# A change to a kernel

A Trainium2 kernel in raw Bass. Each change is traced through the code before it is run; then its result is given, and at the end why.

## The inputs

From the reference program:

~~~python
kernel_name = 'mk_seq_preln_d1_jaxref_r4_8f208d'
~~~

The reference program's inputs, by name, type and shape:

~~~text
L0_attn_x: float32 [2, 2048, 256]
L0_attn_W: float32 [256, 1024]
L0_attn_b: float32 [1024]
L0_attn_input_bias: float32 [256]
L0_attn_scale: float32 [256]
L0_ffn_ln_gamma: float32 [256]
L0_ffn_ln_beta: float32 [256]
L0_ffn_fc1_q: int32 [256, 1024]
L0_ffn_fc1_scales: float32 [2, 1024]
L0_ffn_fc1_bias: float32 [1024]
L0_ffn_fc2_q: int32 [1024, 256]
L0_ffn_fc2_scales: float32 [8, 256]
L0_ffn_fc2_bias: float32 [256]
~~~

## The kernel

This version passes the check below. Parts that the changes do not touch are left out, as marked.

~~~python
from contextlib import ExitStack
import concourse.bass as bass
from concourse import mybir
F32 = mybir.dt.float32
F32R = mybir.dt.float32r
I32 = mybir.dt.int32
ALU = mybir.AluOpType
ACT = mybir.ActivationFunctionType
P = 128
SEQS, STEPS, D = 2, 2048, 256
GATES, F = 4 * D, 1024
T = 512
TT = T // P
CHUNKS = SEQS * STEPS // T
KD = D // P
KF = F // P
GJ = GATES // P
CAP = 10.0
EPS_N, EPS_RMS, EPS_LN = 1e-6, 1e-8, 1e-5
ZERO_POINT = 128.0
GATE_ORDER = [0, 1, 2, 3, 6, 7, 4, 5]
I_TILES, F_TILES, Z_TILES, O_TILES = (0, 1), (2, 3), (4, 5), (6, 7)
COL_B, COL_IB, COL_GAMMA, COL_BETA, COL_B1 = 0, GJ, GJ + KD, GJ + 2 * KD, GJ + 3 * KD
COLS = COL_B1 + KF
XBUFS = 5
YBUFS = 4
TINY = 2.0 ** -60
IDLE_PASSES = 16
def at(c, per, k):
    return per * c + k
def exists(c):
    return 0 <= c < CHUNKS
def layer(nc, x, w_gates, cols, scale_row, fc1_q, fc1_scale_cols, fc2_q, fc2_scales, b2_row, out):
    x_view = x.rearrange("s (c t p) d -> s c p t d", t=TT, p=P)
    out_view = out.rearrange("s (c t p) d -> s c p t d", t=TT, p=P)
    with ExitStack() as ctx:
        def sb(name, shape, dt=F32):
            return ctx.enter_context(nc.sbuf_tensor(name, shape, dt))
        def ps(name, shape):
            return ctx.enter_context(nc.psum_tensor(name, shape, F32))
        def sem(name):
            return ctx.enter_context(nc.semaphore(name))
# ... lines 43 to 51 left out
        s1 = sb("s1", [P, KD, KF])
        tiny = sb("tiny", [P, KF])
        unit = sb("unit", [P, KF])
        per_unit = sb("per_unit", [P, KF])
        ratio = sb("ratio", [P, KF])
        share = sb("share", [P, KF])
# ... lines 58 to 75 left out
        y_hi = sb("y_hi", [P, KF, T], F32R)
        y_lo = sb("y_lo", [P, KF, T], F32R)
# ... lines 78 to 101 left out
        def z_bank(u):
            return z_ps[:, u].rearrange("p n d -> p (n d)")
        def gate_bank(c, j):
            if c == 1 and j in Z_TILES:
                return z_bank(j - Z_TILES[0])
            if c == 3 and j < 4:
                return mm_ps[:, 2 + j % 2]
            return mm_ps[:, (j + 2) % 4 if c == 2 or (c == 1 and j in O_TILES) else j % 4]
        def fc1_bank(c, j):
            if c == 0 and j in (4, 5):
                return z_bank(j - 4)
            return mm_ps[:, j % 4 if c > 0 else j % 6]
        def fc2_out(c, n):
            if c == CHUNKS - 1 and n == TT - 1:
                return mm_ps[:, 0, 0:D]
            return z_ps[:, n // 2, n % 2]
        def xt(c):
            return [y_hi[:, 0:KD], y_lo[:, 0:KD]] if c == 1 else [xt_hi[:], xt_lo[:]]
        ident_ready, half_ready, zeros_ready = sem("ident_ready"), sem("half_ready"), sem("zeros_ready")
        wg_in = [sem(f"wg_in{k}") for k in range(KD)]
        q1_in, q2_in, s1_in, s2_in, col_in, row_in, b2_in = (sem(n) for n in (
            "q1_in", "q2_in", "s1_in", "s2_in", "col_in", "row_in", "b2_in"))
        bias_ready, b2_halved, carry_zeroed = sem("bias_ready"), sem("b2_halved"), sem("carry_zeroed")
        wg_split_hi, wg_split_lo = sem("wg_split_hi"), sem("wg_split_lo")
        w1_scaled, w1_rounded, w1_ready = sem("w1_scaled"), sem("w1_rounded"), sem("w1_ready")
        unit_step, ratio_step, share_ready = sem("unit_step"), sem("ratio_step"), sem("share_ready")
        ratio_spread, share_spread, share_out = sem("ratio_spread"), sem("share_spread"), sem("share_out")
        w2_scaled, w2_rounded, w2_ready = (sem(n) for n in ("w2_scaled", "w2_rounded", "w2_ready"))
        w1_negated, w2_negated = sem("w1_negated"), sem("w2_negated")
        beta_w1, b1_ready = sem("beta_w1"), sem("b1_ready")
        x_half_landed = sem("x_half_landed")
        x_landed = [sem(f"x_landed{b}") for b in range(XBUFS)]
        out_landed = [sem(f"out_landed{u}") for u in range(2)]
        ln1_stat, ln1_r, xn_done = sem("ln1_stat"), sem("ln1_r"), sem("xn_done")
        xt_ready, xt_hi_done, xt_lo_done = sem("xt_ready"), sem("xt_hi_done"), sem("xt_lo_done")
        pre_done, gate_done = sem("pre_done"), sem("gate_done")
        i_ready, iz_ready = sem("i_ready"), sem("iz_ready")
        max_done, den_done, num_done, carried = (sem(n) for n in ("max_done", "den_done", "num_done", "carried"))
        denom_ready, recip_done = sem("denom_ready"), sem("recip_done")
        oc_ready = sem("oc_ready")
        newton_done, h_done, ht_ready = sem("newton_done"), sem("h_done"), sem("ht_ready")
        sq_done, ms_ready, rrms_ready = sem("sq_done"), sem("ms_ready"), sem("rrms_ready")
        hs_done, x1_done = sem("hs_done"), sem("x1_done")
        ln2_stat, ln2_r, g_done = sem("ln2_stat"), sem("ln2_r"), sem("g_done")
        base_r, base_done, biased = sem("base_r"), sem("base_done"), sem("biased")
        gt_ready, gt_hi_done, gt_lo_done = sem("gt_ready"), sem("gt_hi_done"), sem("gt_lo_done")
        fc1_done, silu_done = sem("fc1_done"), sem("silu_done")
        y_hi_done, y_lo_done = sem("y_hi_done"), sem("y_lo_done")
        fc2_done, final_done = sem("fc2_done"), sem("final_done")
        block = ctx.enter_context(nc.Block())
        @block.sync
        def _(sp):
            def load_x(c):
                if c >= XBUFS:
                    for u in range(2):
                        sp.wait_ge(out_landed[u], at(c - XBUFS, 16, 16))
                sp.dma_start(rows[:, c % XBUFS], x_view[c % SEQS, c // SEQS]).then_inc(x_landed[c % XBUFS], 16)
            sp.dma_start(rows[:, 0, 0:2], x_view[0, 0, :, 0:2]).then_inc(x_half_landed, 16)
            sp.dma_start(wg_raw[:, 0], w_gates[0:P, :]).then_inc(wg_in[0], 16)
            sp.dma_start(col[:], cols).then_inc(col_in, 16)
            load_x(1)
            load_x(2)
            sp.dma_start(q1[:], fc1_q.rearrange("(k p) f -> p k f", p=P)).then_inc(q1_in, 16)
            sp.dma_start(scale_bc[:], scale_row.partition_broadcast(P)).then_inc(row_in, 16)
            sp.dma_start(q2[:], fc2_q.rearrange("(k p) f -> p k f", p=P)).then_inc(q2_in, 16)
            sp.wait_ge(wg_split_lo, KD)
            sp.dma_start(s2, fc2_scales.partition_broadcast(P)).then_inc(s2_in, 16)
            sp.dma_start(b2_bc[:], b2_row.partition_broadcast(P)).then_inc(b2_in, 16)
            load_x(3)
            load_x(4)
            for c in range(CHUNKS):
                for u in range(2 if c < CHUNKS - 1 else 1):
                    sp.wait_ge(final_done, at(c, 2, u + 1))
                    sp.dma_start(out_view[c % SEQS, c // SEQS, :, 2 * u:2 * u + 2],
                                 rows[:, c % XBUFS, 2 * u:2 * u + 2]).then_inc(out_landed[u], 16)
                if exists(c + XBUFS):
                    load_x(c + XBUFS)
            c = CHUNKS - 1
            for n in range(2, TT):
                sp.wait_ge(final_done, at(c, 2, n))
                sp.dma_start(out_view[c % SEQS, c // SEQS, :, n], rows[:, c % XBUFS, n]).then_inc(out_landed[1], 16)
            sp.wait_ge(out_landed[0], 16 * CHUNKS)
            sp.wait_ge(out_landed[1], 16 * (CHUNKS + 1))
        @block.tensor
        def _(pe):
            def three_passes(dst, w_pair, w_at, a_pair, a_at, start, stop):
                (wh, wl), (ah, al) = w_pair, a_pair
                pe.matmul(dst, wh[w_at], ah[a_at], start=start, stop=False)
                pe.matmul(dst, wh[w_at], al[a_at], start=False, stop=False)
                return pe.matmul(dst, wl[w_at], ah[a_at], start=False, stop=stop)
            def gates(c, tiles):
                x_hi, x_lo = xt(c)
                for j in tiles:
# ... lines 195 to 202 left out
                    elif c == 3 and j < 4:
                        pe.wait_ge(silu_done, at(0, 8, j + 1))
                    elif c == 3 and j < 6:
                        pe.wait_ge(silu_done, at(0, 8, j + 3))
                    elif j >= 4:
                        pe.wait_ge(gate_done, at(c, 8, j - 3))
                    elif c >= 3:
                        pe.wait_ge(silu_done, at(c - 3, 8, j + 5))
                    elif c == 2 and j < 2:
                        pe.wait_ge(gate_done, at(1, 8, j + 3))
# ... lines 213 to 247 left out
            def fc1(c, tiles):
                for j in tiles:
                    if c == 0 and j in (4, 5):
                        pe.wait_ge(b1_ready, 2)
                    elif c == 0 and j >= 6:
                        pe.wait_ge(silu_done, at(0, 8, j - 5))
                    elif c == 0 and j < 2:
                        pe.wait_ge(gate_done, at(2, 8, j + 7))
                    elif c == 0:
                        pe.wait_ge(gate_done, at(3, 8, j - 1))
                    elif j >= 4:
                        pe.wait_ge(silu_done, at(c, 8, j - 3))
                    elif exists(c + 2):
                        pe.wait_ge(gate_done, at(c + 2, 8, j + 5))
                    else:
                        pe.wait_ge(silu_done, at(c - 1, 8, j + 5))
                    dst = fc1_bank(c, j)
                    f = slice(j * P, j * P + P)
# ... lines 266 to 277 left out
            def fc2(c, tiles):
                for n in tiles:
                    u = n // 2
                    if n % 2 == 0:
                        if c >= 1:
                            pe.wait_ge(final_done, at(c - 1, 2, u + 1))
                        elif n == 0:
                            pe.wait_ge(silu_done, at(0, 8, 6))
                            pe.wait_ge(w2_ready, 16)
                    for k in range(KF):
                        if n == 0:
                            pe.wait_ge(y_lo_done, at(c, 8, k + 1))
                        ins = three_passes(fc2_out(c, n), (y_hi, y_lo), (slice(None), k, slice(n * P, n * P + P)),
                                           (w2_hi, w2_lo), (slice(None), k), k == 0, k == KF - 1)
                    if n % 2 or (c == CHUNKS - 1 and n == 2):
                        ins.then_inc(fc2_done, 1)
            def fc2_both(c, half):
                for k in range(KF):
                    for u in range(2):
                        if half == 0 and k == 0:
                            pe.wait_ge(final_done, at(c - 1, 2, u + 1))
                        if half == 0 and u == 0:
                            pe.wait_ge(y_lo_done, at(c, 8, k + 1))
                        n = 2 * u + half
                        ins = three_passes(z_ps[:, u, half], (y_hi, y_lo), (slice(None), k, slice(n * P, n * P + P)),
                                           (w2_hi, w2_lo), (slice(None), k), k == 0, k == KF - 1)
                        if half and k == KF - 1:
                            ins.then_inc(fc2_done, 1)
            def x_turned(c):
                pe.wait_ge(xn_done, at(c, 4, 4))
                for k in range(KD):
                    if c in (1, 2):
                        pe.wait_ge(xt_lo_done, at(c - 1, 2, k + 1))
                    elif c == 3:
                        pe.wait_ge(hs_done, at(0, 4, 2 * k + 2))
                    elif c > 3:
                        pe.wait_ge(gt_lo_done, at(c - 3, 2, k + 1))
                    for n in range(TT):
                        ins = pe.transpose(t_ps[:, k, n * P:(n + 1) * P], xn[:, n, k * P:(k + 1) * P], ident[:])
                    ins.then_inc(xt_ready, 1)
            def g_turned(c):
                pe.wait_ge(g_done, at(c, 4, 4))
                for k in range(KD):
                    if c == 0:
                        pe.wait_ge(xt_lo_done, at(3, 2, k + 1))
                    else:
                        pe.wait_ge(hs_done, at(c, 4, 2 * k + 2))
                    for n in range(TT):
                        ins = pe.transpose(t_ps[:, k, n * P:(n + 1) * P], g[:, n, k * P:(k + 1) * P], ident[:])
                    ins.then_inc(gt_ready, 1)
# ... lines 328 to 340 left out
            def shifted_bias():
                pe.wait_ge(w1_scaled, KD)
                pe.wait_ge(gate_done, at(1, 8, 6))
                for j in range(KF):
                    for k in range(KD):
                        f = slice(j * P, (j + 1) * P)
                        ins = pe.matmul(z_ps[:, 0, 0, j:j + 1], w1_f[:, f] if k else w1_hi[:, 0, f].bitcast(F32),
                                        col[:, COL_BETA + k:COL_BETA + k + 1], start=(k == 0), stop=(k == KD - 1))
                ins.then_inc(beta_w1, 1)
            def idle_passes(count):
                for _ in range(count):
                    pe.matmul(mm_ps[:, 3], gt_hi[:, 0, 0:P], gt_hi[:, 0], start=True, stop=True)
            def spread(of, bank):
                for j in range(KF):
                    ins = pe.transpose(bank(j // 4)[:, j % 4 * P:j % 4 * P + P], of[:, j:j + 1].to_broadcast([P, P]),
                                       ident[:])
                return ins
            pe.wait_ge(zeros_ready, 1)
            idle_passes(IDLE_PASSES)
            pe.wait_ge(ident_ready, 2)
            pe.wait_ge(ratio_step, 2)
            spread(ratio, z_bank).then_inc(ratio_spread, 1)
            for n in range(TT):
                pe.wait_ge(xn_done, n + 1)
                for k in range(KD):
                    ins = pe.transpose(t_ps[:, k, n * P:(n + 1) * P], xn[:, n, k * P:(k + 1) * P], ident[:])
                    if n == TT - 1:
                        ins.then_inc(xt_ready, 1)
            pe.wait_ge(share_ready, 1)
            spread(share, lambda u: mm_ps[:, 2 + u]).then_inc(share_spread, 1)
            first_two_gates()
            gates(0, range(2, 5))
# ... lines 373 to 422 left out
        def _(act):
            def capped(c):
                return xn[:].rearrange("p t d -> p (t d)").rearrange("p (k m) -> p k m", m=T) if c == 3 else rec[c % 2][:, 1]
# ... lines 426 to 441 left out
            def exp_i(c):
                act.wait_ge(gate_done, at(c, 8, 2))
                act.activation(rec[c % 2][:, 1], capped(c), ACT.Exp, scale=CAP).then_inc(i_ready, 1)
            def reciprocal(c):
                r = rec[c % 2][:, 1]
                act.wait_ge(denom_ready, at(c, 1, 1))
                act.activation(r, rec[c % 2][:, 0], ACT.Ln).then_inc(recip_done, 1)
                act.wait_ge(recip_done, at(c, 2, 1))
                act.activation(r, r, ACT.Exp, scale=-1.0).then_inc(recip_done, 1)
            def x_normalised(c, tiles=range(TT)):
                act.wait_ge(ln1_r, at(c, 2, 2))
                act.wait_ge(xt_ready, at(c - 1, 2, 2))
                if c == 4:
                    act.wait_ge(i_ready, at(3, 1, 1))
                for n in tiles:
                    act.activation(xn[:, n], rows[:, c % XBUFS, n], ACT.Identity, bias=nr1[:, c % 2, n:n + 1],
                                   scale=r1[:, c % 2, n:n + 1]).then_inc(xn_done, 1)
            def x_high(c):
                if c == 2:
                    act.wait_ge(pre_done, at(0, 8, 8))
                elif c >= 3:
                    act.wait_ge(pre_done, at(c - 1, 8, 8))
                for k in range(KD):
                    act.wait_ge(xt_ready, at(c, 2, k + 1))
                    act.activation(xt(c)[0][:, k], t_ps[:, k], ACT.Copy).then_inc(xt_hi_done, 1)
            def g_high(c):
                for k in range(KD):
                    act.wait_ge(gt_ready, at(c, 2, k + 1))
                    act.activation(gt_hi[:, k], t_ps[:, k], ACT.Copy,
                                   scale=col[:, COL_GAMMA + k:COL_GAMMA + k + 1]).then_inc(gt_hi_done, 1)
            def square_sums(c):
                for n in range(TT):
                    if n % 2 == 0:
                        act.wait_ge(ht_ready, at(c, 2, n // 2 + 1))
                    act.activation(g[:, n], t_ps[:, n // 2, n % 2 * D:n % 2 * D + D], ACT.Square,
                                   accum_out=sumsq[:, c % 2, n:n + 1]).then_inc(sq_done, 1)
            def g_normalised(c):
                act.wait_ge(ln2_r, at(c, 2, 2))
                for n in range(TT):
                    act.activation(g[:, n], rows[:, c % XBUFS, n], ACT.Identity, bias=nr2[:, 1, n:n + 1],
                                   scale=r2[:, 1, n:n + 1]).then_inc(g_done, 1)
            def silu_alone(c, tiles):
                for j in tiles:
                    act.wait_ge(fc1_done, at(c, 8, j + 1))
                    if c >= 1 or j >= YBUFS:
                        act.wait_ge(y_lo_done, at(c, 8, j + 1 - YBUFS))
                    act.activation(y[:, j % YBUFS], fc1_bank(c, j), ACT.Silu, bias=b1_all[:, j:j + 1],
                                   scale=unit[:, j:j + 1]).then_inc(silu_done, 1)
            def silu(c, tiles):
                for j in tiles:
                    act.wait_ge(fc1_done, at(c, 8, j + 1))
                    if c >= 1 or j >= YBUFS:
                        act.wait_ge(y_lo_done, at(c, 8, j + 1 - YBUFS))
                    act.activation(y[:, j % YBUFS], fc1_bank(c, j), ACT.Silu, bias=b1_all[:, j:j + 1],
                                   scale=unit[:, j:j + 1]).then_inc(silu_done, 1)
                    act.wait_ge(silu_done, at(c, 8, j + 1))
                    act.activation(y_hi[:, j], y[:, j % YBUFS], ACT.Copy).then_inc(y_hi_done, 1)
            act.dma_start(rows[:, 0, 2:TT], x_view[0, 0, :, 2:TT]).then_inc(x_landed[0], 16)
            act.dma_start(wg_raw[:, 1], w_gates[P:2 * P, :]).then_inc(wg_in[1], 16)
            act.dma_start(s1[:], fc1_scale_cols).then_inc(s1_in, 16)
            act.preload_act_table_set("sigmoid_and_others")
            for k in range(KD):
                act.wait_ge(wg_in[k], 16)
                act.activation(wg_hi[:, k], wg_raw[:, k], ACT.Copy).then_inc(wg_split_hi, 1)
            x_high(0)
            act.wait_ge(share_spread, 1)
            for u in range(2):
                act.activation(share_bc[:, u * T:(u + 1) * T], mm_ps[:, 2 + u], ACT.Copy).then_inc(share_out, 1)
            act.wait_ge(bias_ready, 3)
            gates(0, I_TILES)
            act.preload_act_table_set("natural_log_exp_and_others")
            exp_i(0)
            act.preload_act_table_set("sigmoid_and_others")
            gates(0, F_TILES)
            x_high(1)
            gates(0, range(4, 7))
            act.wait_ge(w1_scaled, 1)
            act.activation(w1_hi[:, 1], w1_f, ACT.Copy).then_inc(w1_rounded, 1)
# ... lines 520 to 547 left out
            act.wait_ge(b1_ready, 2)
            silu(0, range(0, 4))
            silu_alone(0, range(4, KF))
            square_sums(1)
            act.preload_act_table_set("sigmoid_and_others")
# ... lines 553 to 559 left out
            act.preload_act_table_set("silu_and_others")
            silu(1, range(0, 2))
            x_high(4)
            silu(1, range(2, 5))
            square_sums(2)
            silu(1, range(5, KF))
            act.preload_act_table_set("sigmoid_and_others")
            for t in range(4, CHUNKS - 1):
                if t == 4:
                    gates(t, range(GJ))
# ... lines 570 to 573 left out
                    exp_i(t)
                else:
                    gates(t, range(0, 7))
                    x_normalised(t + 1)
# ... lines 578 to 583 left out
                x_high(t + 1)
                silu(t - 2, range(0, 2))
                square_sums(t - 1)
                silu(t - 2, range(2, KF))
                act.preload_act_table_set("sigmoid_and_others")
            gates(7, range(0, 6))
            act.preload_act_table_set("natural_log_exp_and_others")
            reciprocal(6)
            exp_i(7)
            act.preload_act_table_set("sigmoid_and_others")
            gates(7, range(6, GJ))
            g_high(5)
            act.preload_act_table_set("silu_and_others")
            square_sums(6)
            silu(5, range(KF))
            g_normalised(6)
            act.preload_act_table_set("natural_log_exp_and_others")
            reciprocal(7)
            g_high(6)
            act.preload_act_table_set("silu_and_others")
            silu(6, range(0, 2))
            square_sums(7)
            silu(6, range(2, KF))
            g_high(7)
            silu(7, range(KF))
        @block.vector
        def _(dve):
            def ln1_sums(c):
                b = c % XBUFS
                if c == 0:
                    dve.wait_ge(x_half_landed, 16)
                else:
                    dve.wait_ge(x_landed[b], at(c // XBUFS, 16, 16))
                for n in range(TT):
                    if c == 0 and n == 2:
                        dve.wait_ge(x_landed[0], 16)
                    dve.bn_stats(bn1[:, n], rows[:, b, n]).then_inc(ln1_stat, 1)
            def ln1_means(c):
                s = c % 2
                dve.wait_ge(ln1_stat, at(c, 10, TT))
                for n in range(TT):
                    dve.bn_aggr(mv1[:, n], bn1[:, n]).then_inc(ln1_stat, 1)
                dve.wait_ge(ln1_stat, at(c, 10, 2 * TT))
                if c >= 2:
                    dve.wait_ge(ln1_r, at(c - 2, 2, 2))
                dve.tensor_scalar(ve1[:, s], mv1[:, :, 1], EPS_LN, None, ALU.add).then_inc(ln1_stat, 1)
                dve.tensor_scalar(nm1[:, s], mv1[:, :, 0], -1.0, None, ALU.mult).then_inc(ln1_stat, 1)
            def ln1(c):
                ln1_sums(c)
                ln1_means(c)
            def x_normalised(c):
                dve.wait_ge(ln1_r, at(c, 2, 2))
                if c >= 1:
                    dve.wait_ge(xt_ready, at(c - 1, 2, 2))
                for n in range(TT):
                    dve.tensor_scalar(xn[:, n], rows[:, c % XBUFS, n], r1[:, c % 2, n:n + 1], nr1[:, c % 2, n:n + 1],
                                      ALU.mult, ALU.add).then_inc(xn_done, 1)
            def x_low(c):
                for k in range(KD):
                    dve.wait_ge(xt_hi_done, at(c, 2, k + 1))
                    dve.tensor_tensor(xt(c)[1][:, k], t_ps[:, k], xt(c)[0][:, k].bitcast(F32), ALU.subtract
                                      ).then_inc(xt_lo_done, 1)
            def g_low(c):
                for k in range(KD):
                    dve.wait_ge(gt_hi_done, at(c, 2, k + 1))
                    dve.scalar_tensor_tensor(out=gt_lo[:, k], in0=t_ps[:, k],
                                             scalar=col[:, COL_GAMMA + k:COL_GAMMA + k + 1],
                                             in1=gt_hi[:, k].bitcast(F32), op0=ALU.mult, op1=ALU.subtract
                                             ).then_inc(gt_lo_done, 1)
            def maximum(c, blocks):
                s = c % 2
                dve.wait_ge(i_ready, at(c, 1, 1))
                dve.wait_ge(gate_done, at(c, 8, 4))
                if c >= 2:
                    dve.wait_ge(ht_ready, at(c - 2, 2, 2))
                    dve.wait_ge(carried, at(c - 2, 2, 2))
                else:
                    dve.wait_ge(carry_zeroed, 2)
                for k in blocks:
                    dve.tensor_tensor_scan(rec[s][:, 0, k], f_gate[:, s, k], rec[s][:, 1, k], carry[:, s, 0, k:k + 1],
                                           ALU.mult, ALU.max).then_inc(max_done, 1)
            def denominators(c, blocks):
                s = c % 2
                dve.wait_ge(iz_ready, at(c, 1, 1))
                for k in blocks:
                    dve.tensor_tensor_scan(rec[s][:, 1, k], f_gate[:, s, k], rec[s][:, 1, k], carry[:, s, 1, k:k + 1],
                                           ALU.mult, ALU.add).then_inc(den_done, 1)
            def divisor(c):
                s = c % 2
                dve.wait_ge(max_done, at(c, 2, 2))
                dve.wait_ge(den_done, at(c, 2, 2))
                dve.tensor_copy(carry[:, s, 0:2], rec[s][:, 0:2, :, T - 1]).then_inc(carried, 1)
                dve.wait_ge(carried, at(c, 2, 1))
                dve.scalar_tensor_tensor(out=rec[s][:, 0], in0=rec[s][:, 0], scalar=EPS_N, in1=rec[s][:, 1],
                                         op0=ALU.mult, op1=ALU.add).then_inc(denom_ready, 1)
            def numerators(c, blocks=range(KD)):
                s = c % 2
                for k in blocks:
                    dve.tensor_tensor_scan(rec[s][:, 2, k], f_gate[:, s, k], rec[s][:, 2, k], carry[:, s, 2, k:k + 1],
                                           ALU.mult, ALU.add).then_inc(num_done, 1)
                if blocks[-1] < KD - 1:
                    return
                dve.wait_ge(num_done, at(c, 2, 2))
                dve.tensor_copy(carry[:, s, 2], rec[s][:, 2, :, T - 1]).then_inc(carried, 1)
            def input_times_z(c):
                r = rec[c % 2]
                dve.wait_ge(i_ready, at(c, 1, 1))
                dve.wait_ge(gate_done, at(c, 8, 6))
                dve.tensor_tensor(r[:, 2], r[:, 2], r[:, 1], ALU.mult).then_inc(iz_ready, 1)
            def o_times_c(c):
                oc = rec[c % 2][:, 2]
                dve.wait_ge(carried, at(c, 2, 2))
                dve.wait_ge(gate_done, at(c, 8, 8))
                dve.tensor_tensor(oc, oc, o_gate[:, c % 2], ALU.mult).then_inc(oc_ready, 1)
            def newton(c):
                d = rec[c % 2][:, 0]
                dve.wait_ge(recip_done, at(c, 2, 2))
                dve.tensor_tensor(d, d, rec[c % 2][:, 1], ALU.mult).then_inc(newton_done, 1)
            def refined(c):
                v = rec[c % 2][:, 1]
                dve.wait_ge(newton_done, at(c, 2, 1))
                dve.scalar_tensor_tensor(out=v, in0=rec[c % 2][:, 0], scalar=2.0, in1=v, op0=ALU.subtract,
                                         op1=ALU.mult, reverse0=True).then_inc(newton_done, 1)
            def h(c):
                dve.wait_ge(newton_done, at(c, 2, 2))
                dve.wait_ge(oc_ready, at(c, 1, 1))
                dve.tensor_tensor(rec[c % 2][:, 0], rec[c % 2][:, 1], rec[c % 2][:, 2], ALU.mult).then_inc(h_done, 1)
            def mean_square(c):
                dve.wait_ge(sq_done, at(c, 4, 4))
                dve.tensor_scalar(meansq[:, c % 2], sumsq[:, c % 2], 1.0 / D, EPS_RMS, ALU.mult, ALU.add
                                  ).then_inc(ms_ready, 1)
            def h_scaled(c):
                dve.wait_ge(rrms_ready, at(c, 1, 1))
                for n in range(TT):
                    dve.scalar_tensor_tensor(out=g[:, n], in0=t_ps[:, n // 2, n % 2 * D:n % 2 * D + D],
                                             scalar=rrms[:, c % 2, n:n + 1], in1=scale_bc[:],
                                             op0=ALU.mult, op1=ALU.mult).then_inc(hs_done, 1)
            def residual(c):
                b = c % XBUFS
                dve.wait_ge(hs_done, at(c, 4, 4))
                dve.wait_ge(xn_done, at(c, 4, 4))
                dve.tensor_tensor(rows[:, b], rows[:, b], g[:], ALU.add).then_inc(x1_done, 1)
            def ln2_sums(c):
                dve.wait_ge(x1_done, at(c, 1, 1))
                for n in range(TT):
                    dve.bn_stats(bn2[:, n], rows[:, c % XBUFS, n]).then_inc(ln2_stat, 1)
            def ln2(c):
                s = c % 2
                dve.wait_ge(ln2_stat, at(c, 11, TT))
                for n in range(TT):
                    dve.bn_aggr(mv2[:, n], bn2[:, n]).then_inc(ln2_stat, 1)
                dve.wait_ge(ln2_stat, at(c, 11, 2 * TT))
                if c >= 2:
                    dve.wait_ge(base_r, at(c - 2, 3, 3))
                dve.tensor_scalar(ve2[:, s, 1], mv2[:, :, 1], 1.0 + EPS_LN, EPS_LN * EPS_LN, ALU.mult, ALU.add
                                  ).then_inc(ln2_stat, 1)
                dve.tensor_scalar(nm2[:, s], mv2[:, :, 0], -1.0, None, ALU.mult).then_inc(ln2_stat, 1)
                dve.tensor_scalar(ve2[:, s, 0], mv2[:, :, 1], EPS_LN, None, ALU.add).then_inc(ln2_stat, 1)
            def y_low(c, tiles):
                for j in tiles:
                    dve.wait_ge(y_hi_done, at(c, 8, j + 1))
                    dve.tensor_tensor(y_lo[:, j], y[:, j % YBUFS], y_hi[:, j].bitcast(F32), ALU.subtract
                                      ).then_inc(y_lo_done, 1)
            def y_high(c, j):
                dve.wait_ge(silu_done, at(c, 8, j + 1))
                dve.tensor_copy(y_hi[:, j], y[:, j % YBUFS]).then_inc(y_hi_done, 1)
            def base_bias(c):
                b = c % XBUFS
                dve.wait_ge(b2_halved, 1)
                dve.wait_ge(base_done, at(c, 4, 4))
                dve.tensor_tensor(rows[:, b], rows[:, b], b2_bc[:].unsqueeze(1).to_broadcast([P, TT, D]), ALU.add
                                  ).then_inc(biased, 1)
            def last_final(n):
                b = (CHUNKS - 1) % XBUFS
                dve.wait_ge(fc2_done, at(CHUNKS - 1, 2, n))
                dve.wait_ge(biased, CHUNKS)
                dve.scalar_tensor_tensor(out=rows[:, b, n], in0=fc2_out(CHUNKS - 1, n), scalar=0.5, in1=rows[:, b, n],
                                         op0=ALU.mult, op1=ALU.add).then_inc(final_done, 1)
            def final(c, u):
                b = c % XBUFS
                dve.wait_ge(fc2_done, at(c, 2, u + 1))
                dve.wait_ge(biased, c + 1)
                dve.scalar_tensor_tensor(out=rows[:, b, 2 * u:2 * u + 2], in0=z_ps[:, u], scalar=0.5,
                                         in1=rows[:, b, 2 * u:2 * u + 2], op0=ALU.mult, op1=ALU.add
                                         ).then_inc(final_done, 1)
            dve.memset(gt_hi[:, 0].bitcast(F32), 0.0).then_inc(zeros_ready, 1)
            dve.memset(minus_half[:], -0.5).then_inc(half_ready, 1)
            dve.memset(carry[:, :, 0], 1.0).then_inc(carry_zeroed, 1)
            dve.memset(carry[:, :, 1:3], 0.0).then_inc(carry_zeroed, 1)
            ln1(0)
            dve.wait_ge(unit_step, 3)
            dve.reciprocal(per_unit[:], unit[:]).then_inc(ratio_step, 1)
            dve.wait_ge(ratio_step, 1)
            dve.tensor_tensor(ratio[:], s1[:, 1], per_unit[:], ALU.mult).then_inc(ratio_step, 1)
            x_normalised(0)
            for k in range(KD):
                dve.wait_ge(wg_split_hi, k + 1)
                dve.tensor_tensor(wg_lo[:, k], wg_raw[:, k], wg_hi[:, k].bitcast(F32), ALU.subtract
                                  ).then_inc(wg_split_lo, 1)
            x_low(0)
            dve.wait_ge(col_in, 16)
            dve.scalar_tensor_tensor(out=gate_bias[:, 0:2], in0=col[:, 0:2], scalar=1.0,
                                     in1=col[:, COL_IB:COL_IB + KD], op0=ALU.mult, op1=ALU.add).then_inc(bias_ready, 1)
            dve.tensor_scalar(gate_bias[:, 2:4], col[:, 2:4], -1.0, None, ALU.mult)
            dve.tensor_copy(gate_bias[:, 4:6], col[:, 6:8])
            dve.tensor_copy(gate_bias[:, 6:8], col[:, 4:6]).then_inc(bias_ready, 1)
            dve.wait_ge(bias_ready, 2)
            dve.tensor_scalar(gate_bias[:, 0:2], gate_bias[:, 0:2], 1.0 / CAP, None, ALU.mult).then_inc(bias_ready, 1)
            ln1(1)
            ln1(2)
            x_normalised(1)
            dve.wait_ge(q1_in, 16)
            dve.wait_ge(ratio_spread, 1)
            dve.scalar_tensor_tensor(out=w1_f, in0=q1[:, 1], scalar=-ZERO_POINT,
                                     in1=z_ps[:].rearrange("p u n d -> p (u n d)"),
                                     op0=ALU.add, op1=ALU.mult).then_inc(w1_scaled, 1)
            dve.wait_ge(share_out, 2)
            dve.scalar_tensor_tensor(out=w1_hi[:, 0], in0=q1[:, 0], scalar=-ZERO_POINT, in1=share_bc[:],
                                     op0=ALU.add, op1=ALU.mult).then_inc(w1_scaled, 1)
            maximum(0, range(KD))
            x_low(1)
            denominators(0, range(KD))
            divisor(0)
            numerators(0)
            newton(0)
            refined(0)
            x_low(2)
            o_times_c(0)
# ... lines 812 to 816 left out
            h_scaled(0)
            residual(0)
            ln2_sums(0)
            ln2(0)
            ln1_means(4)
# ... lines 822 to 824 left out
            dve.scalar_tensor_tensor(out=w2_f, in0=q2[:], scalar=-ZERO_POINT, in1=s2,
                                     op0=ALU.add, op1=ALU.mult).then_inc(w2_scaled, 1)
            maximum(1, range(KD))
            dve.wait_ge(beta_w1, 1)
            dve.tensor_tensor(b1_all[:], z_ps[:, 0, 0, 0:KF], unit[:], ALU.mult).then_inc(b1_ready, 1)
            dve.wait_ge(b1_ready, 1)
            dve.tensor_tensor(b1_all[:], b1_all[:], col[:, COL_B1:COL_B1 + KF], ALU.add).then_inc(b1_ready, 1)
            denominators(1, range(0, 1))
            g_low(0)
# ... lines 834 to 855 left out
            numerators(2, range(0, 1))
            g_low(1)
            numerators(2, range(1, KD))
            newton(2)
            o_times_c(2)
            refined(2)
            y_low(1, range(0, 1))
            h(2)
            y_low(1, range(1, 2))
            x_low(4)
            base_bias(0)
            y_low(1, range(2, 3))
            mean_square(2)
            y_low(1, range(3, 4))
            final(0, 0)
            h_scaled(2)
            y_low(1, range(4, 5))
            residual(2)
            y_low(1, range(5, 6))
            final(0, 1)
            ln2_sums(2)
            y_low(1, range(6, 7))
            ln2(2)
            y_low(1, range(7, KF))
            maximum(3, range(KD))
            for t in range(4, CHUNKS - 1):
                if t == 4:
# ... lines 883 to 886 left out
                    o_times_c(t - 1)
                    g_low(t - 2)
                    newton(t - 1)
                    refined(t - 1)
                    h(t - 1)
                    x_low(t + 1)
                    base_bias(t - 3)
                    final(t - 3, 0)
                    y_low(t - 2, range(0, 1))
                    input_times_z(t)
                    y_low(t - 2, range(1, 2))
                else:
                    y_low(t - 3, range(6, KF))
                    ln1(t + 1)
                    if t == 5:
                        maximum(t - 1, range(KD))
                    denominators(t - 1, range(KD))
                    divisor(t - 1)
                    numerators(t - 1)
                    o_times_c(t - 1)
                    base_bias(t - 3)
                    newton(t - 1)
                    refined(t - 1)
                    g_low(t - 2)
                    h(t - 1)
                    final(t - 3, 0)
                    input_times_z(t)
                    x_low(t + 1)
                    maximum(t, range(KD))
                    y_low(t - 2, range(0, 2))
                mean_square(t - 1)
                final(t - 3, 1)
                y_low(t - 2, range(2, 3))
                h_scaled(t - 1)
                y_low(t - 2, range(3, 4))
                residual(t - 1)
                y_low(t - 2, range(4, 5))
                ln2_sums(t - 1)
                y_low(t - 2, range(5, 6))
                ln2(t - 1)
            y_low(4, range(6, KF))
            denominators(6, range(KD))
            divisor(6)
            numerators(6)
            o_times_c(6)
            newton(6)
            refined(6)
            h(6)
            input_times_z(7)
            base_bias(4)
            g_low(5)
            maximum(7, range(KD))
            denominators(7, range(KD))
            final(4, 0)
            mean_square(6)
            divisor(7)
            y_low(5, range(0, 1))
            h_scaled(6)
            y_low(5, range(1, 2))
            final(4, 1)
            residual(6)
            y_low(5, range(2, 4))
            ln2_sums(6)
            y_low(5, range(4, 5))
            ln2(6)
            y_low(5, range(5, KF))
            numerators(7)
            base_bias(5)
            o_times_c(7)
            newton(7)
            g_low(6)
            refined(7)
            h(7)
            final(5, 0)
            final(5, 1)
            y_low(6, range(0, 1))
            base_bias(6)
            y_low(6, range(1, 2))
            mean_square(7)
            y_low(6, range(2, 3))
            h_scaled(7)
            y_low(6, range(3, 4))
            residual(7)
            y_low(6, range(4, 5))
            ln2_sums(7)
            ln2(7)
            y_low(6, range(5, KF))
            g_low(7)
            final(6, 0)
            final(6, 1)
            base_bias(7)
            y_low(7, range(KF))
            final(7, 0)
            last_final(2)
            last_final(3)
        @block.gpsimd
        def _(pool):
            def negated(lo, hi, done):
                pool.tensor_scalar(lo, hi.bitcast(F32), -1.0, 0.0, ALU.mult, ALU.add).then_inc(done, 1)
            def whole_added(lo, whole, done, ready):
                pool.wait_ge(done, 1)
                pool.dma_start(lo, whole, accum_op=ALU.add).then_inc(ready, 16)
            def ln1_root(c):
                s = c % 2
                pool.wait_ge(ln1_stat, at(c, 10, 10))
                if c >= 2:
                    pool.wait_ge(xn_done, at(c - 2, 4, 4))
                pool.tensor_tensor(r1[:, s], ve1[:, s], minus_half[:], ALU.pow).then_inc(ln1_r, 1)
                pool.wait_ge(ln1_r, at(c, 2, 1))
                pool.tensor_tensor(nr1[:, s], nm1[:, s], r1[:, s], ALU.mult).then_inc(ln1_r, 1)
            def input_times_z(c):
                r = rec[c % 2]
                pool.wait_ge(i_ready, at(c, 1, 1))
                pool.wait_ge(gate_done, at(c, 8, 6))
                pool.tensor_tensor(r[:, 2], r[:, 2], r[:, 1], ALU.mult).then_inc(iz_ready, 1)
            def rms_root(c):
                pool.wait_ge(ms_ready, at(c, 1, 1))
                pool.tensor_tensor(rrms[:, c % 2], meansq[:, c % 2], minus_half[:], ALU.pow).then_inc(rrms_ready, 1)
            def ln2_root(c):
                s = c % 2
                pool.wait_ge(ln2_stat, at(c, 11, 11))
                if c >= 1:
                    pool.wait_ge(g_done, at(c - 1, 4, 4))
                pool.tensor_tensor(r2[:, 1], ve2[:, s, 1], minus_half[:], ALU.pow).then_inc(ln2_r, 1)
                pool.wait_ge(ln2_r, at(c, 2, 1))
                pool.tensor_tensor(nr2[:, 1], nm2[:, s], r2[:, 1], ALU.mult).then_inc(ln2_r, 1)
            def g_normalised(c):
                pool.wait_ge(ln2_r, at(c, 2, 2))
                for n in range(TT):
                    pool.tensor_scalar(g[:, n], rows[:, c % XBUFS, n], r2[:, 1, n:n + 1], nr2[:, 1, n:n + 1],
                                       ALU.mult, ALU.add).then_inc(g_done, 1)
            def base(c):
                s, b = c % 2, c % XBUFS
                pool.wait_ge(ln2_stat, at(c, 11, 11))
                if c >= 1:
                    pool.wait_ge(base_done, at(c - 1, 4, 4))
                pool.tensor_tensor(r2[:, 0], ve2[:, s, 0], minus_half[:], ALU.pow).then_inc(base_r, 1)
                pool.wait_ge(base_r, at(c, 3, 1))
                pool.tensor_tensor(nr2[:, 0], nm2[:, s], r2[:, 0], ALU.mult).then_inc(base_r, 1)
                pool.tensor_scalar(up2[:], r2[:, 0], 1.0, None, ALU.add).then_inc(base_r, 1)
                pool.wait_ge(base_r, at(c, 3, 3))
                pool.wait_ge(g_done, at(c, 4, 4))
                for n in range(TT):
                    pool.tensor_scalar(rows[:, b, n], rows[:, b, n], up2[:, n:n + 1], nr2[:, 0, n:n + 1],
                                       ALU.mult, ALU.add).then_inc(base_done, 1)
            pool.memset(ident[:], 0.0).then_inc(ident_ready, 1)
            pool.wait_ge(ident_ready, 1)
            pool.affine_select(out=ident[:], in_=ident[:], compare_op=ALU.not_equal, fill=1.0, base=0,
                               pattern=[[-1, P]], channel_multiplier=1).then_inc(ident_ready, 1)
            pool.wait_ge(s1_in, 16)
            pool.tensor_tensor(tiny[:], s1[:, 0], s1[:, 0], ALU.mult).then_inc(unit_step, 1)
            pool.wait_ge(unit_step, 1)
            pool.tensor_scalar(tiny[:], tiny[:], TINY * TINY, 2.0 * TINY, ALU.is_lt, ALU.mult).then_inc(unit_step, 1)
            pool.wait_ge(unit_step, 2)
            pool.tensor_tensor(unit[:], s1[:, 0], tiny[:], ALU.add).then_inc(unit_step, 1)
            pool.wait_ge(half_ready, 1)
            ln1_root(0)
            pool.wait_ge(ratio_step, 1)
            pool.tensor_tensor(share[:], tiny[:], per_unit[:], ALU.mult).then_inc(unit_step, 1)
            pool.wait_ge(unit_step, 4)
            pool.tensor_scalar(share[:], share[:], -1.0, 1.0, ALU.mult, ALU.add).then_inc(share_ready, 1)
            ln1_root(1)
            ln1_root(2)
            input_times_z(0)
            pool.wait_ge(b2_in, 16)
            pool.tensor_scalar(b2_bc[:], b2_bc[:], 0.5, 0.0, ALU.mult, ALU.add).then_inc(b2_halved, 1)
            pool.wait_ge(w1_rounded, 1)
            pool.wait_ge(h_done, at(0, 1, 1))
            negated(w1_lo[:], w1_hi[:, 1], w1_negated)
            ln1_root(3)
            rms_root(0)
            whole_added(w1_lo[:], w1_f, w1_negated, w1_ready)
            pool.wait_ge(x1_done, at(0, 1, 1))
            input_times_z(1)
            ln2_root(0)
            ln1_root(4)
            pool.wait_ge(w2_rounded, 2)
            negated(w2_lo[:], w2_hi[:], w2_negated)
            whole_added(w2_lo[:], w2_f, w2_negated, w2_ready)
            rms_root(1)
            ln2_root(1)
            base(0)
            pool.wait_ge(h_done, at(2, 1, 1))
            input_times_z(3)
            rms_root(2)
            ln2_root(2)
            g_normalised(2)
            for t in range(4, CHUNKS - 1):
                ln1_root(t + 1)
                base(t - 3)
                rms_root(t - 1)
                ln2_root(t - 1)
                g_normalised(t - 1)
            base(4)
            base(5)
            rms_root(6)
            ln2_root(6)
            base(6)
            rms_root(7)
            ln2_root(7)
            g_normalised(7)
            base(7)
def kernel(L0_attn_x, L0_attn_W, L0_attn_b, L0_attn_input_bias, L0_attn_scale, L0_ffn_ln_gamma, L0_ffn_ln_beta,
           L0_ffn_fc1_q, L0_ffn_fc1_scales, L0_ffn_fc1_bias, L0_ffn_fc2_q, L0_ffn_fc2_scales, L0_ffn_fc2_bias):
    import numpy as np
    import concourse.bacc as bacc
    from concourse.bass_utils import run_bass_kernel_spmd
    def by_partition(v):
        return np.asarray(v).reshape(-1, P).T
    arrays = {
        "x": np.asarray(L0_attn_x),
        "w_gates": np.asarray(L0_attn_W),
        "cols": np.ascontiguousarray(np.concatenate([by_partition(v) for v in (
            L0_attn_b, L0_attn_input_bias, L0_ffn_ln_gamma, L0_ffn_ln_beta, L0_ffn_fc1_bias)], axis=1)),
        "scale_row": np.asarray(L0_attn_scale),
        "fc1_q": np.asarray(L0_ffn_fc1_q),
        "fc1_scale_cols": np.ascontiguousarray(np.stack([by_partition(v) for v in np.asarray(L0_ffn_fc1_scales)],
                                                        axis=1)),
        "fc2_q": np.asarray(L0_ffn_fc2_q),
# ... lines 1106 to 1109 left out
    args = [nc.dram_tensor(n, a.shape, mybir.dt.from_np(a.dtype), kind="ExternalInput").ap() for n, a in arrays.items()]
    out = nc.dram_tensor("out", (SEQS, STEPS, D), F32, kind="ExternalOutput").ap()
# ... lines 1112 to 1115 left out
~~~

## The check

Each version is built for the chip and then run in the instruction-level simulator with its race detector on. The run must end, and the outputs must be finite and agree with the reference within bounds. A version can fail by a data race, a semaphore race, a deadlock, NaN or inf, wrong values, a read of memory that it has not written, or a refusal by the build. The simulator fills memory that was never written with NaN and refuses most reads of bytes that still belong to an earlier tile. The race detector takes semaphore waits and drains, with what follows from them, as order. Queue order serves between TensorE's matmuls and transposes, except in the row-tile case below; on another engine it does not order a compute instruction's write after an earlier compute instruction's read, whatever the distance. It also counts as data races, when nothing orders them, two engines on one PSUM bank and 32-partition quadrant, reads included; two matmuls from different row tiles of one tiling mode into one bank and quadrant; and two Pool instructions in which different Q7 cores both read or both write the same 16 partitions, the cores being counted from each operand's start partition. A wait on an engine's compute instruction covers its earlier compute instructions. Most reads of SBUF or PSUM bytes last written under another tensor's name are refused, padding included.

## Change 1, to the kernel above

~~~diff
--- before.py
+++ after.py
@@ -498,7 +498,6 @@
                     act.activation(y_hi[:, j], y[:, j % YBUFS], ACT.Copy).then_inc(y_hi_done, 1)
             act.dma_start(rows[:, 0, 2:TT], x_view[0, 0, :, 2:TT]).then_inc(x_landed[0], 16)
             act.dma_start(wg_raw[:, 1], w_gates[P:2 * P, :]).then_inc(wg_in[1], 16)
-            act.dma_start(s1[:], fc1_scale_cols).then_inc(s1_in, 16)
             act.preload_act_table_set("sigmoid_and_others")
             for k in range(KD):
                 act.wait_ge(wg_in[k], 16)
@@ -603,9 +602,12 @@
             act.preload_act_table_set("silu_and_others")
             silu(6, range(0, 2))
             square_sums(7)
-            silu(6, range(2, KF))
+            silu(6, range(2, 6))
+            silu_alone(6, range(6, KF))
             g_high(7)
-            silu(7, range(KF))
+            for j in range(0, KF, 2):
+                silu(7, range(j, j + 1))
+                silu_alone(7, range(j + 1, j + 2))
         @block.vector
         def _(dve):
             def ln1_sums(c):
@@ -771,10 +773,19 @@
             dve.memset(carry[:, :, 0], 1.0).then_inc(carry_zeroed, 1)
             dve.memset(carry[:, :, 1:3], 0.0).then_inc(carry_zeroed, 1)
             ln1(0)
+            dve.wait_ge(s1_in, 16)
+            dve.tensor_tensor(tiny[:], s1[:, 0], s1[:, 0], ALU.mult).then_inc(unit_step, 1)
+            dve.wait_ge(unit_step, 1)
+            dve.tensor_scalar(tiny[:], tiny[:], TINY * TINY, 2.0 * TINY, ALU.is_lt, ALU.mult).then_inc(unit_step, 1)
+            dve.wait_ge(unit_step, 2)
+            dve.tensor_tensor(unit[:], s1[:, 0], tiny[:], ALU.add).then_inc(unit_step, 1)
             dve.wait_ge(unit_step, 3)
             dve.reciprocal(per_unit[:], unit[:]).then_inc(ratio_step, 1)
             dve.wait_ge(ratio_step, 1)
             dve.tensor_tensor(ratio[:], s1[:, 1], per_unit[:], ALU.mult).then_inc(ratio_step, 1)
+            dve.tensor_tensor(share[:], tiny[:], per_unit[:], ALU.mult).then_inc(unit_step, 1)
+            dve.wait_ge(unit_step, 4)
+            dve.tensor_scalar(share[:], share[:], -1.0, 1.0, ALU.mult, ALU.add).then_inc(share_ready, 1)
             x_normalised(0)
             for k in range(KD):
                 dve.wait_ge(wg_split_hi, k + 1)
@@ -904,11 +915,11 @@
                     divisor(t - 1)
                     numerators(t - 1)
                     o_times_c(t - 1)
-                    base_bias(t - 3)
                     newton(t - 1)
                     refined(t - 1)
                     g_low(t - 2)
                     h(t - 1)
+                    base_bias(t - 3)
                     final(t - 3, 0)
                     input_times_z(t)
                     x_low(t + 1)
@@ -933,9 +944,9 @@
             refined(6)
             h(6)
             input_times_z(7)
+            maximum(7, range(KD))
+            g_low(5)
             base_bias(4)
-            g_low(5)
-            maximum(7, range(KD))
             denominators(7, range(KD))
             final(4, 0)
             mean_square(6)
@@ -943,39 +954,44 @@
             y_low(5, range(0, 1))
             h_scaled(6)
             y_low(5, range(1, 2))
-            final(4, 1)
             residual(6)
             y_low(5, range(2, 4))
             ln2_sums(6)
             y_low(5, range(4, 5))
             ln2(6)
+            final(4, 1)
             y_low(5, range(5, KF))
             numerators(7)
-            base_bias(5)
             o_times_c(7)
             newton(7)
+            refined(7)
             g_low(6)
-            refined(7)
             h(7)
+            base_bias(5)
             final(5, 0)
             final(5, 1)
-            y_low(6, range(0, 1))
-            base_bias(6)
-            y_low(6, range(1, 2))
+            y_low(6, range(0, 2))
             mean_square(7)
             y_low(6, range(2, 3))
             h_scaled(7)
+            residual(7)
             y_low(6, range(3, 4))
-            residual(7)
+            ln2_sums(7)
             y_low(6, range(4, 5))
-            ln2_sums(7)
             ln2(7)
-            y_low(6, range(5, KF))
+            y_low(6, range(5, 6))
+            for j in range(6, KF):
+                y_high(6, j)
+                y_low(6, range(j, j + 1))
+            base_bias(6)
             g_low(7)
             final(6, 0)
             final(6, 1)
             base_bias(7)
-            y_low(7, range(KF))
+            for j in range(KF):
+                if j % 2:
+                    y_high(7, j)
+                y_low(7, range(j, j + 1))
             final(7, 0)
             last_final(2)
             last_final(3)
@@ -1029,22 +1045,13 @@
                 for n in range(TT):
                     pool.tensor_scalar(rows[:, b, n], rows[:, b, n], up2[:, n:n + 1], nr2[:, 0, n:n + 1],
                                        ALU.mult, ALU.add).then_inc(base_done, 1)
+            pool.dma_start(s1[:], fc1_scale_cols).then_inc(s1_in, 16)
             pool.memset(ident[:], 0.0).then_inc(ident_ready, 1)
             pool.wait_ge(ident_ready, 1)
             pool.affine_select(out=ident[:], in_=ident[:], compare_op=ALU.not_equal, fill=1.0, base=0,
                                pattern=[[-1, P]], channel_multiplier=1).then_inc(ident_ready, 1)
-            pool.wait_ge(s1_in, 16)
-            pool.tensor_tensor(tiny[:], s1[:, 0], s1[:, 0], ALU.mult).then_inc(unit_step, 1)
-            pool.wait_ge(unit_step, 1)
-            pool.tensor_scalar(tiny[:], tiny[:], TINY * TINY, 2.0 * TINY, ALU.is_lt, ALU.mult).then_inc(unit_step, 1)
-            pool.wait_ge(unit_step, 2)
-            pool.tensor_tensor(unit[:], s1[:, 0], tiny[:], ALU.add).then_inc(unit_step, 1)
             pool.wait_ge(half_ready, 1)
             ln1_root(0)
-            pool.wait_ge(ratio_step, 1)
-            pool.tensor_tensor(share[:], tiny[:], per_unit[:], ALU.mult).then_inc(unit_step, 1)
-            pool.wait_ge(unit_step, 4)
-            pool.tensor_scalar(share[:], share[:], -1.0, 1.0, ALU.mult, ALU.add).then_inc(share_ready, 1)
             ln1_root(1)
             ln1_root(2)
             input_times_z(0)
@@ -1078,9 +1085,9 @@
                 ln2_root(t - 1)
                 g_normalised(t - 1)
             base(4)
-            base(5)
             rms_root(6)
             ln2_root(6)
+            base(5)
             base(6)
             rms_root(7)
             ln2_root(7)
~~~

### Trace

**Step 1. The hunks.**
- ACT prologue: the `s1` load leaves the ACT queue (`s1_in`).
- ACT tail: chunk 6 tiles 6 and 7, and chunk 7 odd tiles, use `silu_alone`, so ACT no longer writes those `y_hi` tiles or increments `y_hi_done` for them.
- DVE prologue: `tiny`, `unit`, `share` are computed here (`unit_step`, `share_ready`).
- DVE loop: `base_bias(t - 3)` moves behind `h(t - 1)`.
- DVE tail, first part: `maximum(7)` moves ahead of `base_bias(4)` and `g_low(5)`.
- DVE tail, rest: `final(4, 1)`, `base_bias(5)`, `refined(7)`, `residual(7)`, `ln2_sums(7)`, `base_bias(6)` move. `y_high` is added for chunk 6 tiles 6 and 7 and chunk 7 odd tiles.
- Pool prologue: `s1` is loaded here; its five arithmetic instructions go.
- Pool tail: `base(5)` follows `ln2_root(6)`.

**Step 2. The prologue.** Is `s1` written before DVE reads it? Pool's first instruction is the DMA with `then_inc(s1_in, 16)`, and DVE has `dve.wait_ge(s1_in, 16)`. It is a plain copy, which Pool's queue can issue. `tiny` goes through `unit_step` 1 and 2, `unit` through 3, and `per_unit` is covered by `ratio_step` 1 before both `ratio` and the `share` product. The in-place `share` operation waits for `unit_step` 4, and all four increments are now DVE's, each waited for in turn. PE reads `ratio` behind `ratio_step` 2 and `share` behind `share_ready` 1. Shapes are all `[P, KF]`. The removed Pool waits (`s1_in`, `unit_step` 1, 2, 4, `ratio_step` 1) guarded only the removed instructions: `ln1_root(0)` still waits for `half_ready` and `ln1_stat` 10, which come from DVE's `ln1(0)`, before the new block. Nothing is open here.

**Step 3. `base_bias(t - 3)` after `h`.** It waits for `base_done` of chunk t-3. `final(t - 3, 0)` still follows it and waits for `biased` t-2. `newton`, `refined`, `g_low`, `h` touch `rec` and `gt_lo`, not `rows`. The move only delays it.

**Step 4. `maximum(7)` before `g_low(5)`: can it hang?** It needs `i_ready` 8, `gate_done` 60, `ht_ready` 12 and `carried` 12. ACT runs `gates(7, range(0, 6))`, `reciprocal(6)`, `exp_i(7)` before `g_high(5)`, so ACT does not need `g_low(5)` for those. `input_times_z(7)`, directly ahead, already waited for `i_ready` 8 and `gate_done` 62. The only further waits concern older chunks. No cycle arises.

**Step 5. `final(4, 1)` after `ln2(6)`, with `base(5)` moved.** `ln2(6)` waits for `base_r` 15, from `base(4)`, which Pool still issues before `rms_root(6)`. `base(5)` now waits on Pool behind `ln2_root(6)`, which needs `ln2_stat` 77; DVE reaches that in `ln2(6)` without any need for `base(5)`. `ln2(7)` waits for `base_r` 18, from `base(5)`, free by then. PE's `fc2` for chunk 5 waits for `final_done` 10, which is `final(4, 1)`. The DVE items now ahead of it are `y_low(5, ...)` up to tile 4 and need `fc1_done` 45. `fc2` of chunk 5 with n = 0 needs every `y_lo_done` up to 48, so it must be queued behind all of fc1(5) in the running kernel. The PE order itself is partly left out, but this bound shows no new cycle.

**Step 6. Other tail moves.** `base_bias(5)` still precedes `final(5, 0)`, and `base_bias(6)` still precedes `final(6, 0)`. `refined(7)` waits for `newton_done` 15 and does not touch `gt_lo`. `residual(7)` keeps `hs_done` 32 and `xn_done` 32; `ln2_sums(7)` keeps `x1_done` 8.

**Step 7. Chunk 6, two writers of `y_hi_done`.** ACT increments for tiles 0 to 5: values 49 to 54. DVE's `y_low(6, range(5, 6))` waits for 54, so all six ACT increments precede `y_high(6, 6)`. That makes 55, its `y_low` waits for 55; tile 7 makes 56 likewise. ACT's next increment is the copy of `silu(7, 0)`. Could it come before 56? It waits for `fc1_done` 57 and `y_lo_done` 53. It overwrites `y_hi[:, 0]`, read by fc2 of chunk 6, so fc1(7, 0) would have to follow fc2(6), whose k = 7 waits for `y_lo_done` 56. The PE order is not printed, so this place is not decisive.

**Step 8. Chunk 7, first trips.** ACT's order is silu 0, copy 0 (increment), silu 1 (alone), silu 2, copy 2 (increment), silu 3, and so on. DVE's order is `y_low(7, 0)` at `y_hi_done` 57, then `y_high(7, 1)` after `silu_done` 58, then `y_low(7, 1)` at `y_hi_done` 58. The count 58 is meant to be `y_high(7, 1)`. Can ACT's copy 2 supply it instead?

ACT's waits between copy 0 and copy 2 are:
- silu 1: `fc1_done` 58, `y_lo_done` at(7, 8, -2) = 54.
- silu 2: `fc1_done` 59, `y_lo_done` at(7, 8, -1) = 55.
- copy 2: `silu_done` 59.

None depends on `y_high(7, 1)` or on `y_low(7, 0)`, which makes 57. `fc1_done` 59 comes from PE, and `fc1(7, 2)` waits on `silu_done` at(6, 8, 7), with no tie to DVE's chunk 7 tiles. So copy 2 and `y_high(7, 1)` are unordered, and either can raise the count from 57 to 58.

**Step 9. What the wait then fails to cover.** With copy 2 first, `y_low(7, 1)` passes at 58 while `y_high(7, 1)` is in flight. It reads `y_hi[:, 1]` just written on the same engine, and the Trainium skill's page "VectorE: DVE Perf Modes" states that the drain does not make a same-engine read after write safe. Usual timing puts the single DVE copy ahead of ACT's two activations, so values may well be right, but the wait can be met by different increments.

**Step 10. Middle and last trips.** Tile 3: `y_low` waits for 60, meant for `y_high(7, 3)`; ACT's copy 4 waits via silu 4 for `y_lo_done` 57 only. Same ambiguity. Tile 5: `y_low` waits for 62; silu 6 needs `y_lo_done` 59 (tile 2), so copy 6 may supply it. Tile 7: no ACT increment follows. The `y` slots themselves are safe: silu 5 waits for `y_lo_done` 58, behind both readers of slot 1.

**Step 11. Weighing.** The moved blocks close without a cycle. The interleaving in chunk 7 leaves `y_hi_done` >= 58 to be met by ACT's copy 2 or DVE's `y_high(7, 1)`, with nothing ordering them. This holds from the code alone on any schedule a happens-before check examines. The unprotected read of `y_hi[:, 1]` is its consequence. The forecast is a report of a semaphore race on `y_hi_done`, with a data race as the second candidate.

Verdict before the run: it fails with a semaphore race (chance of passing: 6 in 100).

### Result

The version failed with a semaphore race.

~~~text
SemaphoreRace: Activation (I-2857) increments semaphore 177:y_hi_done from 58 to 59 and is not ordered after DVE (I-3737)'s wait for it >= 58, which can be met by DVE (I-3735) (incremented it to 58) and also by this update: on hardware the wait may pass after either.
~~~

## Trying a fix

Step 8 found it: the increment from 58 to 59 is ACT's copy of tile 2, I-3735 is `y_high(7, 1)`, and I-3737 is `y_low(7, 1)`. Step 10's later tiles share the slip. ACT's chunk 7 copies must wait for all earlier `y_hi_done` increments.

~~~diff
--- before.py
+++ after.py
@@ -496,4 +496,6 @@
                                    scale=unit[:, j:j + 1]).then_inc(silu_done, 1)
                     act.wait_ge(silu_done, at(c, 8, j + 1))
+                    if c == CHUNKS - 1:
+                        act.wait_ge(y_hi_done, at(c, 8, j))
                     act.activation(y_hi[:, j], y[:, j % YBUFS], ACT.Copy).then_inc(y_hi_done, 1)
             act.dma_start(rows[:, 0, 2:TT], x_view[0, 0, :, 2:TT]).then_inc(x_landed[0], 16)
~~~

The copies of tiles 0, 2, 4 and 6 now wait for 56, 58, 60 and 62, so each follows the DVE increment that precedes it in the count. Tile 1 of DVE needs only silu 1, already ahead of the wait. The new risk is a cycle through `final(6, 0)` if PE queued fc2(6) behind fc1(7, 7). The reuse of `y_hi` by `silu(7, 0)` makes the opposite order likely. Both engines keep their share of copies. Chance of passing: 90 in 100.

The patched version passed the check.

The run confirms that the waits at 56, 58, 60 and 62 close the race without a cycle; the patched version was not run on a chip. It cures the fault at tiles 1 to 5 of chunk 7, and tiles 6 and 7 never had it, since no ACT increment follows there; but ACT's even copies can no longer run ahead of DVE's odd ones. "must wait" is false: a count of DVE's own would serve. So is "needs only silu 1": `final(6, 0)`, `final(6, 1)` and `y_low(7, 0)` come first. The `fc2(6)` order was guessed, because the lines that give PE's order are left out.

## Why change 1 failed

The rule that decides is the check's: an increment that can meet a wait has to be ordered after that wait, or after the increments that the wait counted. Before the change, ACT alone raised `y_hi_done` for chunks 6 and 7, in its own queue order. Tiles 4 to 7 of chunk 0 already went through `silu_alone`, and the lines that raise the count for them are left out.

A chip can be harmed (not run). If DVE arrives late, ACT's copy 2 has already raised the count, so `y_high(7, 1)` starts and the wait passes without its completion. `y_low(7, 1)` then reads `y_hi[:, 1]` directly behind its writer. The Trainium skill's "VectorE: DVE Perf Modes" gives stale reads measured in same-engine pairs with no wait between them.

The trace in hindsight. Step 8 decided it, and its conclusion holds. Step 2 has one slip without effect: `half_ready` comes from DVE's memset of `minus_half`, not from `ln1(0)`, though still ahead of the new block. Step 1 leaves out that `base_bias(4)` also moves behind `g_low(5)`. Step 5's list of the DVE items now ahead of `final(4, 1)` leaves out `residual(6)`, `ln2_sums(6)` and `ln2(6)`; neither omission affects the forecast. Steps 5 and 7 rested partly on unprinted PE order; step 7's argument that fc1(7, 0) follows fc2(6) was an inference. The patched version keeps all moved blocks, so step 5's doubt about a cycle closes under this check. In chunk 6 it adds only ACT's wait for 56 before the copy of chunk 7 tile 0, so the run does not test step 7's inference alone. The second candidate of steps 9 and 11, the unprotected read of `y_hi[:, 1]`, is absent there: ACT's copy 2 waits for 58 first, so `y_low(7, 1)` passes only on the increment of `y_high(7, 1)`.

To carry over. When alternate tiles of a step move to a second engine but both engines keep raising one counting semaphore, check for each wait whether the other engine's next increment is ordered after that wait or after the increments that the wait counts; either order is enough. Handing over a whole tail of tiles after waiting out the first engine's count is a different case from interleaving, but the first engine's next increment after that tail needs the same check.
